# A change to a kernel

A Trainium2 kernel in raw Bass. Each change is traced through the code before it is run; then its result is given, and at the end why.

## The inputs

From the reference program:

~~~python
kernel_name = 'mk_xattn_ffn_d2_seqx_r4_9d0046'
~~~

The reference program's inputs, by name, type and shape:

~~~text
x: float32 [2, 512, 1024]
ctx_4096: float32 [2, 1024, 1024]
L0_xattn_wq: float32 [1024, 1024]
L0_xattn_wk: float32 [256, 1024]
L0_xattn_wv: float32 [256, 1024]
L0_xattn_wo: float32 [1024, 1024]
L0_xattn_ln_w: float32 [1024]
L0_ffn_W_base: float32 [1024, 1024]
L0_ffn_b_base: float32 [1024]
L0_ffn_W_router: float32 [8, 1024]
L0_ffn_A: float32 [8, 16, 1024]
L0_ffn_B: float32 [8, 1024, 16]
L1_xattn_Wq: float32 [1024, 4096]
L1_xattn_Wk: float32 [1024, 512]
L1_xattn_Wv: float32 [1024, 512]
L1_xattn_Wo: float32 [4096, 1024]
L1_ffn_A_w: float32 [512, 1024]
L1_ffn_B_w: float32 [1024, 512]
L1_ffn_Wq_w: float32 [16, 1024]
L1_ffn_keys: float32 [64, 16]
~~~

## The kernel

This version passes the check below. Parts that the changes do not touch are left out, as marked.

~~~python
from contextlib import ExitStack
import concourse.bass as bass
from concourse import mybir
F32 = mybir.dt.float32
F32R = mybir.dt.float32r
ALU = mybir.AluOpType
ACT = mybir.ActivationFunctionType
X = mybir.AxisListType.X
ds = bass.ds
P = 128
B, T, D = 2, 512, 1024
S = 1024
DC = D // P
TT = T // P
H0, KV0, HD0 = 32, 8, 32
R0 = H0 // KV0
H1, KV1, HD1 = 32, 4, 128
R1 = H1 // KV1
S1 = S + T
C0, C1 = S // P, S1 // P
# ... lines 21 to 27 left out
SCALE1 = 1.0 / float(HD1) ** 0.5
# ... lines 29 to 35 left out
G_KV0, G_Q0, G_WO0, G_K1, G_A0, G_BASE, G_B0, G_V1 = 0, 8, 16, 24, 32, 33, 41, 42
G_KV1, G_WO1, G_Z, G_BW = 50, 58, 90, 98
NG = 102
# ... lines 39 to 41 left out
UT = C0 // 2
GT = R0 * UT
# ... lines 44 to 46 left out
A_KV0, A_Q0, A_WO0, A_K1, A_BASE, A_V1, A_KV1, A_WO1, A_BW = 0, 8, 16, 24, 32, 40, 48, 56, 88
F_KV0, F_WO0, F_K1, F_BASE, F_V1, F_KV1, F_WO1, F_BW = 0, 1, 2, 3, 4, 5, 6, 10
V_KV0, V_Q0, V_K1, V_V1, V_KV1 = 0, 8, 16, 24, 32
NACC = 96
# ... lines 51 to 55 left out
STAGE = ([SLOT_C, SLOT_C + 1, SLOT_E, SLOT_E + 1]
         + [SLOT_S, SLOT_S + 1, SLOT_E, SLOT_E + 1, SLOT_V, SLOT_V + 1, SLOT_C, SLOT_C + 1] * 2
         + [SLOT_A + i for i in range(4)] + [SLOT_F + i for i in range(4)])
NST = len(STAGE)
ST_K0, ST_K1, ST_V1, ST_KV1 = 0, 4, 12, 20
PT1 = 3
NPT = 3
NUSED = 4
KVL = 8 * 16
# ... lines 65 to 68 left out
def block_program(nc, x_in, ctxT, w_kv0, w_kv1, wq0, wo0, lnw, wbase, bbase, a0, b0, wr0,
                  wq1, wo1, aw, bw, wr1, keysT, out):
    ctx = ExitStack()
    with ctx:
        def sb(name, shape, dt, stack=ctx):
            return stack.enter_context(nc.sbuf_tensor(name, shape, dt))
        def sem(name):
            return ctx.enter_context(nc.semaphore(name))
        k0s = nc.dram_tensor("k0s", [B, 2, KV0 * HD0, S], F32).ap()
        k1s = nc.dram_tensor("k1s", [B, 2, KV1, P, S1], F32).ap()
        sum0s = nc.dram_tensor("sum0s", [B, KV0, R0 * T], F32).ap()
        inv0s = nc.dram_tensor("inv0s", [B, KV0, R0 * T], F32).ap()
        v1s = nc.dram_tensor("v1s", [B, 2, C1, P, KV1 * HD1], F32).ap()
# ... lines 82 to 119 left out
        nmh, nml = ah[0:R0, 0, :], al[0:R0, 0, :]
# ... lines 121 to 127 left out
        with ExitStack() as part:
            v0h = sb("v0h", [P, C0, KV0 * HD0], F32R, part)
            v0l = sb("v0l", [P, C0, KV0 * HD0], F32R, part)
            with ExitStack() as inner:
                ch = sb("ch", [P, DC, S], F32R, inner)
                cl = sb("cl", [P, DC, S], F32R, inner)
                craw = sb("craw", [P, 2, S], F32, inner)
# ... lines 135 to 144 left out
        with ExitStack() as part:
            e1 = sb("e1", [P, 2 * TT, S1], F32, part)
            ph1 = sb("ph1", [P, PT1, T], F32R, part)
            pl1 = sb("pl1", [P, PT1, T], F32R, part)
            k1h = sb("k1h", [P, S1], F32R, part)
            k1l = sb("k1l", [P, S1], F32R, part)
            v1h = sb("v1h", [P, C1, P], F32R, part)
            v1l = sb("v1l", [P, C1, P], F32R, part)
            q1h = sb("q1h", [P, 2, T], F32R, part)
            q1l = sb("q1l", [P, 2, T], F32R, part)
# ... lines 155 to 167 left out
        ps = ctx.enter_context(nc.psum_tensor("ps", [P, 8, 512], F32))
        TB1 = (3, 4, 5)
        PVB, QB = 6, 7
# ... lines 171 to 182 left out
        ctx_landed = [sem(f"ctx_landed{i}") for i in range(2)]
        ctx_hi = sem("ctx_hi")
        ctx_lo = sem("ctx_lo")
        g_landed = [sem(f"g_landed{i}") for i in range(2)]
        g_hi = sem("g_hi")
        g_lo = sem("g_lo")
# ... lines 189 to 196 left out
        acc_evac = sem("acc_evac")
# ... lines 198 to 203 left out
        xt_lo = sem("xt_lo")
        qt_done = sem("qt_done")
        qt_hi = sem("qt_hi")
# ... lines 207 to 213 stand in the diff
        s0_ready = sem("s0_ready")
        mx0_done = sem("mx0_done")
        nm_turned = sem("nm_turned")
        nm_hi = sem("nm_hi")
# ... lines 218 to 230 left out
        s_ready = sem("s_ready")
        mx_done = sem("mx_done")
        e_done = sem("e_done")
# ... lines 234 to 239 left out
        p_used = sem("p_used")
# ... lines 241 to 253 left out
        def tile1(b, h, j, t):
            return b * NTILE + h * (R1 * TT) + (j * TT + t)
        def chunk1(b, h, j, c):
            return b * NCHUNK + h * (R1 * C1) + (j * C1 + c)
# ... lines 258 to 267 left out
        def item_bank(g, k):
            return SB0 + (g * NI0 + k) % 2
# ... lines 270 to 280 left out
        def early0(n):
            if n < 2 * GT:
                return [(0, n)]
            if n == 2 * GT + 1:
                return [(0, 2 * GT)]
            if n == 2 * GT + 3:
                return [(1, 0)]
            return [(1, n - 2 * GT - 4)] if n > 2 * GT + 4 else []
        def sum0_count(b, g, j):
            return b * (H0 * 8) + (g * R0 + j) // 2 * 16 + 32
        def head1(b, h, j):
# ... lines 292 to 297 stand in the diff
            else:
                eng.wait_ge(g_used, G(b, w_last) + w_extra)
        def stored(b, i):
            slot = STAGE[i]
            return st_done[slot], b * (STAGE.count(slot) * 32) + STAGE[:i + 1].count(slot) * 32
        def wait_slot(eng, b, i):
            if STAGE[i] in STAGE[:i]:
                semaphore, count = stored(b, i)
# ... lines 306 to 311 stand in the diff
                k = slot - SLOT_C
                return craw[:, k, 0:T].bitcast(F32R), craw[:, k, T:2 * T].bitcast(F32R)
            if slot < SLOT_V:
                k = 2 * (slot - SLOT_E)
                return stx[:, k, :], stx[:, k + 1, :]
            if slot < SLOT_A:
                k = 2 * (slot - SLOT_V)
                room = v0l[:, :, :].rearrange("p (s a) n -> p s (a n)", s=4)
                return room[:, k, :], room[:, k + 1, :]
            if slot >= SLOT_F:
                k = slot - SLOT_F
                return e1[:, k, 0:T].bitcast(F32R), e1[:, k, T:2 * T].bitcast(F32R)
            k = 2 * (slot - SLOT_A)
            return act[:, k, :].bitcast(F32R), act[:, k + 1, :].bitcast(F32R)
        @block.sync
        def _(sp):
            def wait(semaphore, value):
                sp.wait_ge(semaphore, value)
                sp.sem_inc(sp_steps, 1)
            sp.dma_start(lnw_sb[:, :], lnw).then_inc(const_dma, 16)
            sp.dma_start(wr0_raw[:, :, :], wr0.rearrange("(c p) e -> p c e", p=P)).then_inc(const_dma, 16)
            sp.dma_start(wr1_raw[:, :, :], wr1.rearrange("(c p) e -> p c e", p=P)).then_inc(const_dma, 16)
            sp.dma_start(keys_sb[:, :], keysT).then_inc(const_dma, 16)
            sp.sem_inc(out_stored, 16)
# ... lines 336 to 343 stand in the diff
                    sp.dma_start(qraw[:, :, :], src).then_inc(q_landed, 16)
                def rows(w, c, lo=0, n=D):
                    return w[c * P:(c + 1) * P, lo:lo + n]
                def wq0_tile(g):
# ... lines 348 to 360 stand in the diff
                def store(i, acc, dst_h, dst_l):
                    wait(acc_evac, b * NACC + (acc + 2))
                    high, low = stage(i)
                    sp.dma_start(dst_h, high.bitcast(F32)).then_inc(st_done[STAGE[i]], 16)
                    sp.dma_start(dst_l, low.bitcast(F32)).then_inc(st_done[STAGE[i]], 16)
                def wait_stores(first, last):
                    for slot in sorted(set(STAGE[first:last])):
                        wait(*stored(b, max(i for i in range(first, last) if STAGE[i] == slot)))
                def k0_dst(part, i):
                    return k0s[ds(b, 1), part, (i // 2) * P:(i // 2 + 1) * P, (i % 2) * T:(i % 2 + 1) * T].rearrange("a p s -> p (a s)")
                def k1_dst(part, h, s0):
# ... lines 372 to 380 left out
                def pack_k(g):
                    for r in range(3):
                        sp.dma_start(kp[r * HD0:(r + 1) * HD0, g % 3, :].bitcast(F32),
                                     k0s[ds(b, 1), r // 2, g * HD0:(g + 1) * HD0, :].rearrange("a p s -> p (a s)")).then_inc(k_packed[g % 2], 16)
# ... lines 385 to 388 left out
                def pack_max(g):
                    wait(mx0_done, item0(b, g, 2 * GT) + (4 if g + 1 < KV0 else 3))
                    for r, row in ((0, nmh), (1, nml)):
                        sp.dma_start(qp[NK0 + r:NK0 + r + 1, g % 2, :, :].bitcast(F32), row.bitcast(F32)).then_inc(m_packed[g % 2], 16)
                def store_sum(g, j):
                    wait(low0_out, head0(b, g, j) + 1)
                    sp.dma_start(sum0s[ds(b, 1), g, j * T:(j + 1) * T], low0[VW - 1:VW, j % 2, :]).then_inc(sum0_stored[j % 2], 16)
                def load_sums(g):
                    wait(sum0_stored[0], sum0_count(b, g, 2))
                    wait(sum0_stored[1], sum0_count(b, g, 3))
                    sp.dma_start(sum0[:, :], sum0s[ds(b, 1), g, :].rearrange("a (p n) -> (a p) n", p=P)).then_inc(sum0_landed, 16)
                def store_inverses(g):
                    wait(inv0_done, b * KV0 + g + 1)
                    sp.dma_start(inv0s[ds(b, 1), g, :].rearrange("a (p n) -> (a p) n", p=P), inv0[:, :]).then_inc(inv0_stored, 16)
                def load_inverses(g):
                    wait(inv0_stored, b * (KV0 * 16) + (g + 1) * 16)
                    if g > 0:
                        wait(act0_done, b * KV0 + g)
                    for j in range(R0):
                        sp.dma_start(rb0[j * HD0:(j + 1) * HD0, :],
                                     inv0s[ds(b, 1), g, j * T:(j + 1) * T].to_broadcast([HD0, T])).then_inc(rb0_landed, 16)
                wait_stores(ST_K0, ST_K1)
                wait(acc_evac, b * NACC + (A_KV0 + 9))
                pack_k(0)
                pack_k(1)
                wait(acc_evac, b * NACC + (A_Q0 + 2))
# ... lines 415 to 417 left out
                wait(acc_evac, b * NACC + (A_Q0 + 3))
# ... lines 419 to 425 left out
                wait(acc_evac, b * NACC + (A_Q0 + 9))
                def next_q(g, j):
                    if g + 2 < KV0:
                        wait(st_ready, tile0(b, g, j, UT - 1) + 1)
                        pack_q(g + 2, j)
                for g in range(KV0):
                    more, later = g + 1 < KV0, g + 2 < KV0
                    if g > 0:
                        next_q(g - 1, 3)
                    if later:
                        if g > 0:
                            wait(st_ready, tile0(b, g, 0, 0))
                        pack_k(g + 2)
                    if g > 0:
                        store_sum(g - 1, 2)
                    next_q(g, 0)
                    if g > 0:
# ... lines 443 to 455 stand in the diff
                    store_sum(g, 1)
                store_sum(KV0 - 1, 2)
                store_sum(KV0 - 1, 3)
                load_sums(KV0 - 1)
                store_inverses(KV0 - 1)
                load_inverses(KV0 - 1)
                wait(pv0_done, tile0(b, KV0 - 1, R0 - 1, UT - 1) + 1)
                load_ctx(1, 0)
                load_ctx(1, 1)
                sp.dma_start(bias_sb[:, :], bbase.rearrange("(a d) -> a d", a=1).to_broadcast([P, D])).then_inc(bias_landed, 16)
# ... lines 466 to 471 left out
                for c in range(1, DC):
                    load_g(G_K1 + c, rows(w_kv1, c, 0, 512), 512)
                load_g(G_A0, a0.rearrange("(c p) n -> p c n", p=P))
                load_g(G_BASE, rows(wbase, 0))
                for i in range(8):
                    store(ST_K1 + i, A_K1 + i, k1_dst(0, i // 2, (i % 2) * T), k1_dst(1, i // 2, (i % 2) * T))
                    if i == 3:
                        load_g(G_BASE + 1, rows(wbase, 1))
                for c in range(2, DC):
                    load_g(G_BASE + c, rows(wbase, c))
                load_g(G_B0, b0)
                for c in range(DC):
# ... lines 484 to 534 stand in the diff
            sp.wait_ge(out_stored, B * (TT * 16) + 16)
        @block.tensor
        def _(pe):
# ... lines 538 to 542 left out
            pe.sem_inc(p_used, NUSED)
            pe.sem_inc(qt_done, 1)
            pe.wait_ge(const_ready, 3)
            for b in range(B):
                def wait_acc(n):
                    pe.wait_ge(acc_evac, b * NACC + (n + 1))
                def gemm(w0, extra, acc, chunks, before=None):
                    n = len(chunks)
                    for c in range(n):
                        s = (w0 + c) % 2
                        for wait in chunks[c][0]:
                            wait()
                        pe.wait_ge(g_lo, G(b, w0 + c) + extra)
# ... lines 556 to 565 left out
                def evacuated(n, extra=0):
                    def wait(k):
                        pe.wait_ge(acc_evac, b * NACC + extra + (n + k + 2))
                    return wait
# ... lines 570 to 577 left out
                def ctx_chunk(pas, c):
                    return [lambda: pe.wait_ge(ctx_lo, b * (2 * DC) + (pas * DC + c + 1))]
# ... lines 580 to 590 left out
                def split_x(p):
                    def wait(c):
                        pe.wait_ge(xt_lo, b * (4 * DC) + (p * DC + c + 1))
                    return wait
# ... lines 595 to 606 left out
                def turn_max0(g):
                    pe.wait_ge(mx0_done, item0(b, g, 2 * GT) + 1)
# ... lines 609 to 611 left out
                    tr.then_inc(nm_turned, 1)
# ... lines 613 to 618 left out
                for g in range(KV0):
                    pe.wait_ge(g_lo, G(b, G_Q0 + g))
# ... lines 621 to 626 left out
                            mm.then_inc(g_used, 1)
                        if g >= 2:
                            stream0(early0((g - 2) * DC + c))
# ... lines 630 to 637 stand in the diff
                    if cs[-1] == DC - 1:
                        mm.then_inc(qt_done, 1)
                def transpose_p(bank, e, c, exps):
# ... lines 641 to 645 left out
                def broadcast_rinv(bank, src, ready, count, u):
# ... lines 647 to 650 left out
                def scores0(g, j, u):
# ... lines 652 to 654 left out
                    pe.wait_ge(exp0_done, n + GT + 1)
# ... lines 656 to 660 left out
                def pv0(g, j, u):
# ... lines 662 to 668 left out
                    else:
                        pe.wait_ge(exp0_done, tile0(b, g, j, u) + (GT + 3))
# ... lines 671 to 718 left out
                pe.wait_ge(g_lo, G(b, G_A0))
# ... lines 720 to 747 left out
                def kv1_bank(c, s, k):
                    if k < 4:
                        w = slice(k * P, (k + 1) * P)
                        return [(ps[:, k, :], gh[:, s, w], gl[:, s, w], xh[:, c, :], xl[:, c, :], True, True)]
                    w = slice((k - 4) * P, (k - 3) * P)
# ... lines 753 to 760 stand in the diff
                        w = slice(t * P, (t + 1) * P)
                        for k in range(3):
                            m = slice(k * 512, (k + 1) * 512)
                            mm = mm3(ps[:, s_bank(j, t) + k, :], q1h[:, j % 2, w], q1l[:, j % 2, w], k1h[:, m], k1l[:, m], True, True)
# ... lines 765 to 803 stand in the diff
                                broadcast_rinv(QB, lambda i: rinv[:, j % 2, i, 0:1].to_broadcast([P, P]), rinv_done, unit1(b, h, j) + 1, unit1(b, h, j))
                    for step in pending:
                        pv1(*step)
                    def output1_read(k):
                        if k == PVB:
                            pe.wait_ge(act_done, unit1(b, h, R1 - 1) + 2)
                    gemm(G_WO1, h * DC, A_WO1, [(split_act(X_WO1 + c, h * R1), ring_bank) for c in range(R1)], output1_read)
                transpose_x(3)
                router(3)
                for c in range(DC):
                    s = (G_Z + c) % 2
                    pe.wait_ge(g_lo, G(b, G_Z + c))
# ... lines 816 to 834 left out
        def _(sc):
            def hi(o, i, scale=1.0):
                return sc.activation(o, i, ACT.Copy, scale=scale)
            sc.sem_inc(e_done, 2)
            sc.sem_inc(rb_done, 1)
            sc.sem_inc(exp0_done, GT + 2)
            sc.wait_ge(const_dma, 16 * 4)
            sc.wait_ge(dve_c, 3)
            hi(wrh[:, :, RC0:RC0 + E0], wr0_raw[:, :, :]).then_inc(const_hi, 1)
            hi(wrh[:, :, 0:RD1], wr1_raw[:, :, :]).then_inc(const_hi, 1)
            for b in range(B):
                def g_split(w, extra=0, slots=0):
                    sc.wait_ge(g_landed[w % 2], b * (NG * 8) + slots + (w // 2 + 1) * 16)
                    sc.wait_ge(g_used, G(b, w - 2) + extra)
                    n = cols_of(w)
                    hi(gh[:, w % 2, 0:n], graw[:, w % 2, 0:n]).then_inc(g_hi, 1)
                def q_split(u):
                    sc.wait_ge(q_landed, u * 16 + 16)
                    sc.wait_ge(qt_done, u + 1)
                    hi(qwh[:, :, :], qraw[:, :, :]).then_inc(q_hi, 1)
                def a_split(c, w, extra=0):
                    sc.wait_ge(g_used, G(b, w - 2) + extra)
                    hi(ah[:, c % 2, :], act[:, c, :]).then_inc(a_hi, 1)
                def evac(k, o, phase, w_last):
                    wait_bank(sc, b, phase, k, w_last)
                    hi(o, ps[:, k, :]).then_inc(ev_hi, 1)
                def xt_split(p):
                    for c in range(DC):
                        sc.wait_ge(xt_ready, b * (4 * DC) + (p * DC + c + 1))
                        hi(xh[:, c, :], ps[:, c, :], lnw_sb[:, c:c + 1] if p == 0 else 1.0).then_inc(xt_hi, 1)
                def ctx_split(pas, c):
                    sc.wait_ge(ctx_landed[c % 2], b * (2 * DC * 8) + (pas * DC // 2 + c // 2 + 1) * 16)
                    hi(ch[:, c, :], craw[:, c % 2, :]).then_inc(ctx_hi, 1)
                for c in range(DC):
                    g_split(G_KV0 + c)
                    ctx_split(0, c)
                g_split(G_Q0)
                for k in range(8):
# ... lines 873 to 889 stand in the diff
                def exp0(g, j, u):
                    n = tile0(b, g, j, u)
                    k = st_bank(u)
                    s = ps[:, k:k + 2, :].rearrange("p a n -> p (a n)")
                    sc.wait_ge(st_ready, n + 1)
                    if u < UT - 1:
# ... lines 896 to 899 left out
                        if m >= RP0:
                            last = m - RP0
                            sc.wait_ge(pv0_done, b * NT0 + (last // (UT - 1) * UT + last % (UT - 1) + 1))
                        sc.activation(ph0[:, m % RP0, :], s, ACT.Exp).then_inc(exp0_done, 1)
                    else:
                        if g * R0 + j >= 2:
                            sc.wait_ge(pv0_done, tile0(b, g, j, u) - 2 * UT + 1)
                        sc.activation(ex[:, j % 2, :], s, ACT.Exp).then_inc(exp0_done, 1)
                def low_out0(g, j):
                    sc.wait_ge(pv0_done, tile0(b, g, j, UT - 1) + 1)
                    sc.wait_ge(sum0_stored[j % 2], sum0_count(b, g, j) - 16)
                    sc.copy(low0[VR:VW, j % 2, :], ps[VR:VW, OB0[j % 2], :]).then_inc(low0_out, 1)
                def p_split(n, bank, o, slot, slots):
                    sc.wait_ge(t_ready, n + 1)
                    sc.wait_ge(p_used, n + (1 + NUSED - slots))
                    hi(o[:, slot, :], ps[:, bank, :]).then_inc(p_hi, 1)
                def copy_rb(u, o, bank):
                    sc.wait_ge(rb_ready, u + 1)
                    sc.wait_ge(act_done, u + 1)
# ... lines 919 to 931 stand in the diff
                low_out0(KV0 - 1, R0 - 1)
                for c in range(2, DC):
                    g_split(G_WO0 + c)
# ... lines 935 to 956 left out
                sc.wait_ge(*stored(b, ST_K1))
# ... lines 958 to 962 left out
                    wait_slot(sc, b, ST_V1 + k)
                    evac(k, stage(ST_V1 + k)[0], F_V1, G_V1 + 7)
                g_split(G_KV1 + 1)
# ... lines 966 to 971 stand in the diff
                for h in range(KV1):
                    def exp1(j, t):
                        sc.wait_ge(mx_done, tile1(b, h, j, t) + 1)
                        k = s_bank(j, t)
                        sc.activation(e1[:, (j % 2) * TT + t, :], ps[:, k:k + 3, :].rearrange("p a n -> p (a n)"),
# ... lines 977 to 998 stand in the diff
                            if j == R1 - 1 and t < 2:
                                g_split(G_WO1 + t, h * DC, h * (DC * 8))
                                sc.wait_ge(act_done, unit1(b, h, t) + 2)
                                a_split(t, G_WO1 + t, h * DC)
                    for c in range(2, R1):
                        g_split(G_WO1 + c, h * DC, h * (DC * 8))
                        sc.wait_ge(act_done, unit1(b, h, c) + 2)
                        a_split(c, G_WO1 + c, h * DC)
# ... lines 1007 to 1026 left out
        def _(po):
            po.sem_inc(g_lo, 2)
            po.sem_inc(q_lo, 1)
            po.sem_inc(lo0_pool, NACC)
# ... lines 1031 to 1035 left out
            for b in range(B):
                def lo(o, i, h):
                    return po.tensor_tensor(o, i, h.bitcast(F32), ALU.subtract)
                def g_split(w, extra=0):
                    po.wait_ge(g_hi, b * NG + extra + (w + 1))
                    n = cols_of(w)
                    s = w % 2
                    lo(gl[:, s, 0:n], graw[:, s, 0:n], gh[:, s, 0:n]).then_inc(g_lo, 1)
                def q_split(u):
                    po.wait_ge(q_hi, u + 1)
                    lo(qwl[:, :, :], qraw[:, :, :], qwh[:, :, :]).then_inc(q_lo, 1)
# ... lines 1047 to 1049 left out
                def ctx_split(pas, c):
                    po.wait_ge(ctx_hi, b * (2 * DC) + (pas * DC + c + 1))
                    lo(cl[:, c, :], craw[:, c % 2, :], ch[:, c, :]).then_inc(ctx_lo, 1)
# ... lines 1053 to 1057 left out
                def lay_values(g):
# ... lines 1059 to 1064 left out
                    po.tensor_tensor(vx[:, g % 2, :, 0:HD0], v0h[:, C0 - 2:C0, own].bitcast(F32), v0l[:, C0 - 2:C0, own].bitcast(F32), ALU.add).then_inc(vw_ready, 1)
# ... lines 1066 to 1069 left out
                po.wait_ge(g_lo, G(b, G_Q0 + 3))
# ... lines 1071 to 1082 left out
                def lo0(g, j, u):
                    n = split0(g, j, u)
                    po.wait_ge(exp0_done, tile0(b, g, j, u) + (GT + 3))
                    lo(pl0[:, n % RP0, :], e0[:, n % RE0, :], ph0[:, n % RP0, :]).then_inc(lo0_pool, 1)
# ... lines 1087 to 1089 left out
                for g in range(KV0):
                    for j in range(R0):
                        for u in range(UT - 1):
# ... lines 1093 to 1099 stand in the diff
                    g_split(G_WO0 + c)
                    ctx_split(1, c - 2)
                ctx_split(1, 6)
# ... lines 1103 to 1112 left out
                add.then_inc(bias_added, 1)
                for w in range(G_A0, G_KV1 + 8):
                    g_split(w)
# ... lines 1116 to 1123 stand in the diff
                g_split(G_Z + 1)
                inv_root(4)
                for w in range(G_Z + 2, NG):
                    g_split(w)
        @block.vector
        def _(v):
            v.sem_inc(p_lo, NPT)
            v.sem_inc(acc_evac, 1)
            v.sem_inc(act_done, 1)
            v.sem_inc(qt_lo, 1)
# ... lines 1134 to 1146 left out
            for b in range(B):
# ... lines 1148 to 1153 left out
                def lo(o, i, h):
# ... lines 1155 to 1191 left out
                def evac(k, i, o, h):
                    v.wait_ge(ev_hi, b * NEV + (i + 1))
                    lo(o, ps[:, k, :], h).then_inc(acc_evac, 1)
                def add_banks(phase, w_last, ph_extra=0, w_extra=0):
                    for k in range(8):
                        wait_bank(v, b, phase, k, w_last, ph_extra, w_extra)
                        xs = x[:, k // 2, (k % 2) * 512:(k % 2 + 1) * 512]
                        v.tensor_tensor(xs, ps[:, k, :], xs, ALU.add).then_inc(acc_evac, 1)
                def added(n):
                    v.wait_ge(acc_evac, b * NACC + (n + 1))
                def a_split(c, i, extra=0):
                    v.wait_ge(a_hi, b * NA + extra + (i + 1))
                    lo(al[:, c % 2, :], act[:, c, :], ah[:, c % 2, :]).then_inc(a_lo, 1)
# ... lines 1205 to 1213 left out
                def max0(g, k):
                    j, t, half = k // (2 * TT), k // 2 % TT, k % 2
                    v.wait_ge(s0_ready, b * (2 * NT0) + (g * 2 * GT + k + 1))
                    v.tensor_reduce(half0[:, t, j, half:half + 1], ps[:, item_bank(g, k), :], X, ALU.max).then_inc(mx0_done, 1)
                def join_max0(g):
                    v.wait_ge(mx0_done, item0(b, g, 2 * GT) + 2)
# ... lines 1220 to 1225 stand in the diff
                    for g, k in items:
                        if k < 2 * GT:
                            if k == 1 and g > 0:
                                split_max0(g - 1)
                            max0(g, k)
                        if k == 2 * GT - 1:
                            join_max0(g)
                        if k == 2 * GT and g == KV0 - 1:
                            split_max0(g)
                for g in range(KV0):
                    v.wait_ge(ev_hi, b * NEV + (V_Q0 + g + 1))
                    scaled_lo(ql[:, g, :], ps[:, g, :], SCALE0, qh[:, g, :]).then_inc(acc_evac, 1)
# ... lines 1238 to 1240 left out
                def q_evac(i, j, o, scale, h):
                    v.wait_ge(qt_hi, i + 1)
                    scaled_lo(o, ps[:, q_bank(j), :], scale, h).then_inc(qt_lo, 1)
                def p_split(n, bank, o, h, slot):
                    v.wait_ge(p_hi, n + 1)
                    lo(o[:, slot, :], ps[:, bank, :], h[:, slot, :]).then_inc(p_lo, 1)
# ... lines 1247 to 1249 left out
                def scale_out(u, o, rb, n):
                    v.wait_ge(p_used, n + (1 + NUSED))
                    v.wait_ge(rb_done, u + 2)
                    v.tensor_tensor(o, ps[:, PVB, :], rb, ALU.mult).then_inc(act_done, 1)
                def fold0(g, j):
                    v.wait_ge(low0_out, head0(b, g, j) + 1)
                    v.tensor_tensor(act[j * HD0:(j + 1) * HD0, g, :], ps[0:HD0, OB0[j % 2], :], low0[VR:VR + HD0, j % 2, :],
                                    ALU.add).then_inc(o0_free, 1)
                def invert0(g):
                    v.wait_ge(sum0_landed, b * (KV0 * 16) + (g + 1) * 16)
                    v.reciprocal(inv0[:, :], sum0[:, :]).then_inc(inv0_done, 1)
                for g in range(KV0):
                    for i in range(GT):
# ... lines 1263 to 1274 stand in the diff
                invert0(KV0 - 1)
                for c in range(2, DC):
                    a_split(c, X_WO0 + c)
# ... lines 1278 to 1319 left out
                for k in range(8):
                    evac(k, V_KV1 + k, *reversed(stage(ST_KV1 + k)))
                for h in range(KV1):
                    def max1(j, t):
# ... lines 1324 to 1333 stand in the diff
                            if j < R1 - 1:
                                max1(j + 1, t)
                            if t == 0:
                                invert(u, rinv[:, j % 2, :, 0], rs[:, j % 2, :, 0], tile1(b, h, j, TT - 1) + 3)
                            for i in range(3):
                                p_split(chunk1(b, h, j, 3 * t + i), TB1[i % NPT], pl1, ph1, i % PT1)
                                if t == 0 and i == 0 and j > 0:
# ... lines 1341 to 1347 stand in the diff
                        a_split(c, X_WO1 + c, h * R1)
                    add_banks(F_WO1, G_WO1 + 7, h * 7, h * DC)
                added(A_WO1 + 8 * KV1)
# ... lines 1351 to 1425 left out
~~~

## The check

Each version is built for the chip and then run in the instruction-level simulator with its race detector on. The run must end, and the outputs must be finite and agree with the reference within bounds. A version can fail by a data race, a semaphore race, a deadlock, NaN or inf, wrong values, a read of memory that it has not written, or a refusal by the build. The simulator fills memory that was never written with NaN and refuses most reads of bytes that still belong to an earlier tile.

## Change 1, to the kernel above

~~~diff
--- before.py
+++ after.py
@@ -207,7 +207,8 @@
         qt_lo = sem("qt_lo")
         q_packed = [[sem(f"q_packed{i}{j}") for j in range(R0)] for i in range(2)]
         k_packed = [sem(f"k_packed{i}") for i in range(2)]
-        kv_landed = sem("kv_landed")
+        k1_landed = sem("k1_landed")
+        v1_landed = sem("v1_landed")
         m_packed = [sem(f"m_packed{i}") for i in range(2)]
         vw_ready = sem("vw_ready")
         ones_laid = sem("ones_laid")
@@ -292,6 +293,8 @@
             return b * H1 + h * R1 + j
         ROUTER, ROUTED, LOW0, GATE0, ZB0, GATE1 = 0, 5, 6, 7, 1, (0, 5, 6, 7)
         NLN, NFP, NFA, NFD = 5, 6, 4, 11
+        def projects(h, j):
+            return h * R1 + j + 2 < H1 and not (h > 0 and j == 0)
         def wait_bank(eng, b, phase, k, w_last, ph_extra=0, w_extra=0):
             if k < 7:
                 eng.wait_ge(acc_done, b * NDONE + ph_extra + (phase * 7 + k + 1))
@@ -306,6 +309,8 @@
                 eng.wait_ge(semaphore, count - 32)
         def stage(i):
             slot = STAGE[i]
+            if i == ST_KV1:
+                return k1h[:, S:S1], k1l[:, S:S1]
             if slot < SLOT_C:
                 return sgh[:, slot - SLOT_S, :], sgl[:, slot - SLOT_S, :]
             if slot < SLOT_E:
@@ -336,8 +341,8 @@
             for i in range(2):
                 sp.sem_inc(sum0_stored[i], 16)
             for b in range(B):
-                def load_g(w, src, cols=D, extra=0):
-                    wait(g_lo, b * NG + extra + (w + 1))
+                def load_g(w, src, cols=D, extra=0, of=b):
+                    wait(g_lo, of * NG + extra + (w + 1))
                     sp.dma_start(graw[:, w % 2, 0:cols], src).then_inc(g_landed[w % 2], 16)
                 def load_q(u, src):
                     wait(q_lo, u + 1)
@@ -348,13 +353,14 @@
                     return wq0.rearrange("(c p) n -> p c n", p=P)[:, :, ds(g * P, P)]
                 def wq1_tile(n):
                     return wq1.rearrange("(c p) n -> p c n", p=P)[:, :, ds(n * P, P)]
-                def load_ctx(pas, c):
+                def load_ctx(pas, c, of=b):
                     if c >= 2:
-                        wait(ctx_lo, b * (2 * DC) + (pas * DC + c - 1))
-                    sp.dma_start(craw[:, c % 2, :], ctxT[ds(b, 1), c * P:(c + 1) * P, :].rearrange("a p s -> p (a s)")).then_inc(ctx_landed[c % 2], 16)
+                        wait(ctx_lo, of * (2 * DC) + (pas * DC + c - 1))
+                    sp.dma_start(craw[:, c % 2, :], ctxT[ds(of, 1), c * P:(c + 1) * P, :].rearrange("a p s -> p (a s)")).then_inc(ctx_landed[c % 2], 16)
                 for c in range(DC):
-                    load_g(G_KV0 + c, rows(w_kv0, c, 0, 512), 512)
-                    load_ctx(0, c)
+                    if b == 0 or c >= 2:
+                        load_g(G_KV0 + c, rows(w_kv0, c, 0, 512), 512)
+                        load_ctx(0, c)
                     if c == 1:
                         wait(out_stored, b * (TT * 16) + 16)
                         sp.dma_start(x[:, :, :], x_in[ds(b, 1)].rearrange("a (t p) d -> p (a t) d", p=P)).then_inc(x_landed, 16)
@@ -443,13 +449,14 @@
                         store_sum(g - 1, 3)
                         load_sums(g - 1)
                     next_q(g, 1)
+                    store_sum(g, 0)
                     if g > 0:
                         store_inverses(g - 1)
-                        load_inverses(g - 1)
-                    store_sum(g, 0)
                     if more:
                         pack_max(g + 1)
-                    else:
+                    if g > 0:
+                        load_inverses(g - 1)
+                    if not more:
                         load_g(G_WO0 + 2, rows(wo0, 2))
                         load_g(G_WO0 + 3, rows(wo0, 3))
                     next_q(g, 2)
@@ -484,51 +491,61 @@
                     load_g(G_V1 + c, rows(w_kv1, c, 512, 512), 512)
                 def load_k1(h, lo, hi):
                     for part, dst in ((0, k1h), (1, k1l)):
-                        sp.dma_start(dst[:, lo:hi].bitcast(F32), k1s[ds(b, 1), part, ds(h, 1), :, lo:hi].rearrange("a h p s -> p (a h s)")).then_inc(kv_landed, 16)
+                        sp.dma_start(dst[:, lo:hi].bitcast(F32), k1s[ds(b, 1), part, ds(h, 1), :, lo:hi].rearrange("a h p s -> p (a h s)")).then_inc(k1_landed, 16)
                 def load_v1(h, lo, hi):
                     for part, dst in ((0, v1h), (1, v1l)):
-                        sp.dma_start(dst[:, lo:hi, :].bitcast(F32), v1s[ds(b, 1), part, lo:hi, :, ds(h * HD1, HD1)].rearrange("a c p n -> p (a c) n")).then_inc(kv_landed, 16)
+                        sp.dma_start(dst[:, lo:hi, :].bitcast(F32), v1s[ds(b, 1), part, lo:hi, :, ds(h * HD1, HD1)].rearrange("a c p n -> p (a c) n")).then_inc(v1_landed, 16)
+                load_q(head1(b, 0, 0), wq1_tile(0))
                 load_g(G_KV1, rows(w_kv1, 0))
                 load_g(G_KV1 + 1, rows(w_kv1, 1))
                 for i in range(8):
                     store(ST_V1 + i, A_V1 + i, v1_dst(0, i), v1_dst(1, i))
                 load_g(G_KV1 + 2, rows(w_kv1, 2))
                 load_g(G_KV1 + 3, rows(w_kv1, 3))
-                load_q(head1(b, 0, 0), wq1_tile(0))
                 wait_stores(ST_V1, ST_KV1)
                 load_k1(0, 0, S)
                 load_v1(0, 0, C0)
                 for c in range(4, DC):
                     load_g(G_KV1 + c, rows(w_kv1, c))
-                for i in range(8):
+                load_q(head1(b, 0, 1), wq1_tile(1))
+                for i in range(1, 8):
                     if i < 4:
                         store(ST_KV1 + i, A_KV1 + i, k1_dst(0, i, S), k1_dst(1, i, S))
                     else:
                         store(ST_KV1 + i, A_KV1 + i, v1_dst(0, C0 + i - 4), v1_dst(1, C0 + i - 4))
-                wait(*stored(b, ST_KV1))
-                load_k1(0, S, S1)
-                wait_stores(ST_KV1, NST)
+                wait_stores(ST_KV1 + 1, NST)
                 load_v1(0, C0, C1)
-                def head_weights(h, more):
-                    for j in range(1, R1):
+                def load_head(h, j):
+                    if h * R1 + j < H1:
                         load_q(head1(b, h, j), wq1_tile(h * R1 + j))
-                    for c in range(DC):
-                        if c == 4 and more:
-                            load_q(head1(b, h + 1, 0), wq1_tile((h + 1) * R1))
-                            wait(s_ready, tile1(b, h + 1, 0, 0))
-                            load_k1(h + 1, 0, S)
-                            load_k1(h + 1, S, S1)
-                            wait(p_used, chunk1(b, h + 1, 0, 0) + NUSED)
-                            load_v1(h + 1, 0, C0)
-                            load_v1(h + 1, C0, C1)
-                        load_g(G_WO1 + c, wo1[ds(h * (R1 * HD1) + c * P, P), :], extra=h * DC)
-                for h in range(KV1 - 1):
-                    head_weights(h, True)
-                head_weights(KV1 - 1, False)
+                def load_wo1(h, c):
+                    load_g(G_WO1 + c, wo1[ds(h * (R1 * HD1) + c * P, P), :], extra=h * DC)
+                for h in range(KV1):
+                    load_wo1(h, 0)
+                    load_wo1(h, 1)
+                    for j in range(2, R1 + 2):
+                        load_head(h, j)
+                    if h + 1 < KV1:
+                        wait(s_ready, tile1(b, h + 1, 0, 0))
+                        load_k1(h + 1, 0, S)
+                        load_k1(h + 1, S, S1)
+                    for c in range(2, 4):
+                        load_wo1(h, c)
+                    if h + 1 < KV1:
+                        wait(p_used, chunk1(b, h + 1, 0, 0) + NUSED)
+                        load_v1(h + 1, 0, C0)
+                        load_v1(h + 1, C0, C1)
+                    for c in range(4, DC):
+                        load_wo1(h, c)
                 for c in range(DC):
                     load_g(G_Z + c, rows(aw, c, 0, N1), N1)
                 for c in range(ZB):
                     load_g(G_BW + c, rows(bw, c))
+                if b + 1 < B:
+                    wait(p_used, chunk1(b, KV1 - 1, R1 - 1, C1 - 1) + (1 + NUSED))
+                    for c in range(2):
+                        load_g(G_KV0 + c, rows(w_kv0, c, 0, 512), 512, 0, b + 1)
+                        load_ctx(0, c, b + 1)
                 for t in range(TT):
                     wait(acc_evac, b * NACC + (A_BW + 2 * t + 3))
                     sp.dma_start(out[ds(b, 1), t * P:(t + 1) * P].rearrange("a p d -> p (a d)"), x[:, t, :]).then_inc(out_stored, 16)
@@ -630,8 +647,9 @@
                 def q_project(h, j, cs):
                     if cs[0] == 0:
                         pe.wait_ge(q_lo, head1(b, h, j) + 2)
-                        pe.wait_ge(qt_lo, head1(b, h, j) + 1)
-                        if j >= 3:
+                        if h > 0 or j > 1:
+                            pe.wait_ge(qt_lo, head1(b, h, j) + 1)
+                        if h > 0 or j >= 3:
                             pe.wait_ge(rb_done, unit1(b, h, j) - 1)
                     for c in cs:
                         mm = mm3(ps[:, q_bank(j), :], qwh[:, c, :], qwl[:, c, :], xh[:, c, :], xl[:, c, :], c == 0, c == DC - 1)
@@ -753,8 +771,14 @@
                     return [(ps[:, k, :], xh[:, c, w], xl[:, c, w], gh[:, s, 512:], gl[:, s, 512:], True, True)]
                 gemm(G_KV1, 0, A_KV1, [([], kv1_bank)] * DC, split_x(2))
                 for h in range(KV1):
+                    def emptied1(k):
+                        pe.wait_ge(acc_evac, b * NACC + (h - 1) * 8 + (A_WO1 + k + 2))
                     def scores1(j, t):
                         a = tile1(b, h, j, t)
+                        if j == 0 and t < 2:
+                            emptied1(3 * t + 2)
+                        if j == 0 and t == 0:
+                            pe.wait_ge(k1_landed, b * (14 * 16) + (2 + 4 * h) * 16)
                         pe.wait_ge(e_done, a + (2 if j > 0 else 1))
                         if t == 0:
                             pe.wait_ge(qt_lo, head1(b, h, j) + 2)
@@ -765,39 +789,49 @@
                         mm.then_inc(s_ready, 1)
                     def pv1(j, c):
                         if c == 0:
+                            if j == 0:
+                                pe.wait_ge(v1_landed, (b * KV1 + h + 1) * 64)
+                                emptied1(PVB)
                             pe.wait_ge(act_done, unit1(b, h, j) + 1)
                         pe.wait_ge(p_lo, chunk1(b, h, j, c) + (1 + NPT))
                         mm3(ps[:, PVB, :], v1h[:, c, :], v1l[:, c, :], ph1[:, c % PT1, :], pl1[:, c % PT1, :],
                             c == 0, c == C1 - 1).then_inc(p_used, 1)
-                    pe.wait_ge(acc_evac, b * NACC + h * 8 + (A_WO1 - 3))
-                    q_project(h, 0, list(range(DC)))
-                    pe.wait_ge(kv_landed, b * (KV1 * KVL) + h * KVL + KVL)
-                    pe.wait_ge(acc_evac, b * NACC + h * 8 + (A_WO1 + 1))
-                    scores1(0, 0)
-                    scores1(0, 1)
-                    q_project(h, 1, [0, 1])
-                    scores1(0, 2)
-                    q_project(h, 1, [2, 3])
-                    scores1(0, 3)
-                    q_project(h, 1, [4, 5, 6, 7])
+                    if h == 0:
+                        emptied1(TB1[0])
+                        q_project(h, 0, list(range(DC)))
+                        scores1(0, 0)
+                        emptied1(QB)
+                        q_project(h, 1, [0, 1])
+                        scores1(0, 1)
+                        q_project(h, 1, [2, 3])
+                        scores1(0, 2)
+                        q_project(h, 1, [4, 5, 6, 7])
+                        scores1(0, 3)
+                    else:
+                        scores1(0, 0)
+                        scores1(0, 1)
+                        emptied1(QB)
+                        q_project(h, 2, [0, 1, 2, 3])
+                        scores1(0, 2)
+                        q_project(h, 2, [4, 5, 6, 7])
+                        scores1(0, 3)
                     q_steps = [{3: [0, 1], 4: [2], 5: [3], 6: [4, 5], 7: [6], 8: [7]}, {c: [c - 1] for c in range(1, DC + 1)}]
                     pending = []
                     for j in range(R1):
                         for t in range(TT):
-                            ahead = 2 if j == 0 and t == 0 else 0
                             for i in range(3):
-                                if i == ahead and j < R1 - 1:
+                                if i == 0 and j < R1 - 1:
                                     scores1(j + 1, t)
                                 c = 3 * t + i
                                 pe.wait_ge(p_lo, chunk1(b, h, j, c) + 1)
                                 transpose_p(TB1[c % NPT], e1[:, (j % 2) * TT:(j % 2) * TT + TT, :], c, tile1(b, h, j, TT - 1) + 3)
-                                if c in q_steps[j > 0] and j < R1 - 2:
+                                if c in q_steps[j > 0] and projects(h, j):
                                     q_project(h, j + 2, q_steps[j > 0][c])
                                 pending.append((j, c))
                                 while len(pending) > LAG1 or pending[0][0] < j:
                                     pv1(*pending.pop(0))
                             if t == 3:
-                                if j < R1 - 2:
+                                if h * R1 + j + 2 < H1:
                                     pe.wait_ge(qt_lo, head1(b, h, j) + 4)
                                 else:
                                     pe.wait_ge(rb_done, unit1(b, h, j) + 1)
@@ -873,17 +907,12 @@
                     evac(k, stage(ST_K0 + k)[0] if k < 4 else v0h[:, 2 * k - 8:2 * k - 6, :].rearrange("p a n -> p (a n)"), F_KV0, G_KV0 + 7)
                 g_split(G_Q0 + 1)
                 xt_split(0)
-                def split_max0(g):
-                    sc.wait_ge(nm_turned, b * KV0 + g + 1)
-                    hi(nmh, ps[0:R0, item_bank(g, 2 * GT), :]).then_inc(nm_hi, 1)
                 for i in range(ST_K0, ST_K1):
                     sc.wait_ge(*stored(b, i))
                 for g in range(KV0):
                     sc.wait_ge(g_used, G(b, G_Q0 + g))
                     hi(qh[:, g, :], ps[:, g, :], SCALE0).then_inc(ev_hi, 1)
                     g_split(G_Q0 + g + 2)
-                    if g == 5:
-                        split_max0(0)
                 def q_evac(h, j, o, scale):
                     sc.wait_ge(qt_done, head1(b, h, j) + 2)
                     hi(o, ps[:, q_bank(j), :], scale).then_inc(qt_hi, 1)
@@ -919,13 +948,10 @@
                     sc.copy(o, ps[:, bank, :]).then_inc(rb_done, 1)
                 for g in range(KV0):
                     for i in range(GT):
-                        if i == 10 and g + 1 < KV0:
-                            split_max0(g + 1)
                         exp0(g, i // UT, i % UT)
-                        if i == UT - 1 and g > 0:
-                            low_out0(g - 1, R0 - 1)
-                        elif i % UT == UT - 1 and i > UT:
-                            low_out0(g, i // UT - 1)
+                        if i % UT == 0 and g * R0 + i // UT >= 2:
+                            low_out0(*divmod(g * R0 + i // UT - 2, R0))
+                low_out0(KV0 - 1, R0 - 2)
                 for t in range(2):
                     sc.wait_ge(act0_done, b * KV0 + t + 1)
                     a_split(t, G_WO0 + t)
@@ -966,6 +992,7 @@
                 xt_split(2)
                 for c in range(2, DC):
                     g_split(G_KV1 + c)
+                q_split(head1(b, 0, 0))
                 for k in range(8):
                     wait_slot(sc, b, ST_KV1 + k)
                     evac(k, stage(ST_KV1 + k)[0], F_KV1, G_KV1 + 7)
@@ -977,22 +1004,27 @@
                                       ACT.Exp, bias=nmax[:, j % 2, t:t + 1], accum_out=rs[:, j % 2, t, 0:1]).then_inc(e_done, 1)
                     def p_split1(j, c):
                         p_split(chunk1(b, h, j, c), TB1[c % NPT], ph1, c % PT1, PT1)
-                    q_split(head1(b, h, 0))
-                    q_evac(h, 0, q1h[:, 0, :], SCALE1)
-                    q_split(head1(b, h, 1))
-                    for t in range(TT):
-                        exp1(0, t)
-                    q_evac(h, 1, q1h[:, 1, :], SCALE1)
-                    q_split(head1(b, h, 2))
+                    if h == 0:
+                        q_evac(h, 0, q1h[:, 0, :], SCALE1)
+                        q_split(head1(b, h, 1))
+                        for t in range(3):
+                            exp1(0, t)
+                        q_evac(h, 1, q1h[:, 1, :], SCALE1)
+                        exp1(0, 3)
+                        q_split(head1(b, h, 2))
+                    else:
+                        for t in range(TT):
+                            exp1(0, t)
+                        q_evac(h, 2, q1h[:, 0, :], SCALE1)
                     for j in range(R1):
                         for t in range(TT):
                             for i in range(3):
                                 if i == 2 and j < R1 - 1:
                                     exp1(j + 1, t)
                                 p_split1(j, 3 * t + i)
-                                if t == 3 and i == 0 and j < R1 - 3:
+                                if t == 3 and i == 0 and h * R1 + j + 3 < H1:
                                     q_split(head1(b, h, j + 3))
-                            if t == 2 and j < R1 - 2:
+                            if t == 2 and projects(h, j):
                                 q_evac(h, j + 2, q1h[:, j % 2, :], SCALE1)
                             if t == TT - 1:
                                 copy_rb(unit1(b, h, j), rb1[:, :], QB)
@@ -1093,7 +1125,7 @@
                             lo0(g, j, u)
                             if j == 1 and u == 0 and 0 < g < KV0 - 1:
                                 lay_values(g + 1)
-                            if j == 2 and u == 2 and g > 0:
+                            if j == 3 and u == 2 and g > 0:
                                 scale0(g - 1)
                 scale0(KV0 - 1)
                 for c in range(2, DC):
@@ -1116,8 +1148,9 @@
                     if w == G_V1 + 3:
                         inv_root(3)
                 for h in range(KV1):
-                    for j in range(R1):
-                        q_split(head1(b, h, j))
+                    for j in range(0 if h == 0 else 3, R1 + 3):
+                        if h * R1 + j < H1:
+                            q_split(head1(b, h, j))
                     for c in range(R1):
                         g_split(G_WO1 + c, h * DC)
                 g_split(G_Z)
@@ -1220,6 +1253,8 @@
                     v.sem_inc(dve_steps, 1)
                     v.tensor_reduce(nm0[:, :, :], half0[:, :, :, :], X, ALU.max, negate=True).then_inc(nm_found, 1)
                 def split_max0(g):
+                    v.wait_ge(nm_turned, b * KV0 + g + 1)
+                    v.tensor_copy(nmh, ps[0:R0, item_bank(g, 2 * GT), :]).then_inc(nm_hi, 1)
                     v.wait_ge(nm_hi, b * KV0 + g + 1)
                     lo(nml, ps[0:R0, item_bank(g, 2 * GT), :], nmh).then_inc(mx0_done, 1)
                 def stream0(items):
@@ -1263,12 +1298,11 @@
                         if g + 1 < KV0:
                             for items in ahead0(g, i):
                                 stream0(items)
-                        if i == UT - 1 and g > 0:
-                            fold0(g - 1, R0 - 1)
-                        elif i % UT == UT - 1 and i > UT:
-                            fold0(g, i // UT - 1)
-                        if i == 8 and g > 0:
+                        if i % UT == 1 and g * R0 + i // UT >= 2:
+                            fold0(*divmod(g * R0 + i // UT - 2, R0))
+                        if i == 10 and g > 0:
                             invert0(g - 1)
+                fold0(KV0 - 1, R0 - 2)
                 for t in range(2):
                     a_split(t, X_WO0 + t)
                 fold0(KV0 - 1, R0 - 1)
@@ -1324,10 +1358,16 @@
                         v.wait_ge(s_ready, tile1(b, h, j, t) + 1)
                         v.tensor_reduce(nmax[:, j % 2, t:t + 1], ps[:, s_bank(j, t):s_bank(j, t) + 3, :].rearrange("p a n -> p (a n)"), X, ALU.max,
                                         negate=True).then_inc(mx_done, 1)
-                    q_evac(head1(b, h, 0), 0, q1l[:, 0, :], SCALE1, q1h[:, 0, :])
-                    for t in range(TT):
-                        max1(0, t)
-                    q_evac(head1(b, h, 1), 1, q1l[:, 1, :], SCALE1, q1h[:, 1, :])
+                    if h == 0:
+                        q_evac(head1(b, h, 0), 0, q1l[:, 0, :], SCALE1, q1h[:, 0, :])
+                        for t in range(3):
+                            max1(0, t)
+                        q_evac(head1(b, h, 1), 1, q1l[:, 1, :], SCALE1, q1h[:, 1, :])
+                        max1(0, 3)
+                    else:
+                        for t in range(TT):
+                            max1(0, t)
+                        q_evac(head1(b, h, 2), 2, q1l[:, 0, :], SCALE1, q1h[:, 0, :])
                     for j in range(R1):
                         u = unit1(b, h, j)
                         for t in range(TT):
@@ -1341,7 +1381,7 @@
                                     scale_out(u - 1, act[:, j - 1, :], rb1[:, :], chunk1(b, h, j - 1, C1 - 1))
                             if j == R1 - 1 and t < 2:
                                 a_split(t, X_WO1 + t, h * R1)
-                            if t == 2 and j < R1 - 2:
+                            if t == 2 and projects(h, j):
                                 q_evac(head1(b, h, j) + 2, j + 2, q1l[:, j % 2, :], SCALE1, q1h[:, j % 2, :])
                     scale_out(unit1(b, h, R1 - 1), act[:, R1 - 1, :], rb1[:, :], chunk1(b, h, R1 - 1, C1 - 1))
                     for c in range(2, R1):
~~~

### Trace

1. Hunks in order.
- `kv_landed` becomes `k1_landed` and `v1_landed`.
- `projects(h, j)` is new.
- `stage(ST_KV1)` now points at `k1h[:, S:S1]` and `k1l[:, S:S1]`.
- `load_g` and `load_ctx` take `of`; the first two KV0 and context chunks of the next batch are prefetched into `graw` and `craw`.
- `store_sum`, `pack_max` and `load_inverses` are reordered.
- The layer-1 loads on sync are reordered through `load_head` and `load_wo1`.
- PE: waits in `q_project`, new `emptied1`, a split start for h == 0 and h > 0, and `projects` in the j loop.
- Scalar: `split_max0` leaves, `low_out0` is delayed, `q_split` and `q_evac` run across heads.
- Pool: `scale0` moves and the `q_split` ranges change.
- Vector: `split_max0` gains the `nmh` copy, `fold0` is delayed, and `q_evac` is split by head.

2. Do the new landing counts agree? Head 0 issues only `load_k1(0, 0, S)`, which is two DMAs or 32. Heads 1 to 3 issue four each, 64. A batch gives 32 + 192 = 224 = `14 * 16`. PE waits `b * (14 * 16) + (2 + 4 * h) * 16`: 32 at h=0, 96 at h=1, 224 at h=3. `load_v1` gives 64 per head, and the wait is `(b * KV1 + h + 1) * 64`. The counts agree.

3. Who writes `k1h[:, S:S1]` for head 0? `evac(k, stage(ST_KV1 + k)[0], ...)` with k=0 writes the high part, and the vector evac writes the low part. Bank 0 of `kv1_bank` holds key head 0 over 512 columns, the shape of S:S1 (1024 to 1536). The store of i=0 is skipped, and `wait_stores(ST_KV1 + 1, NST)` skips its slot, which is used once (index 20, `SLOT_A`). PE reaches `scores1(0, 0)` after `emptied1(2)`, value 52, so the vector evacs of banks 0 to 2 are complete, and each follows its scalar write through `ev_hi`. This is ordered.

4. Can the prefetch of batch 1 overwrite live data? `craw` may share bytes with layer-1 buffers, but sync first waits `chunk1(b, KV1 - 1, R1 - 1, C1 - 1) + (1 + NUSED)`, hence every `pv1` of the batch. `load_g(0, of=b+1)` waits `g_lo >= (b+1)*102 + 1`; with the initial 2, that is 101 splits in batch 0, so w=100, the last in slot 0, is split. w=1 needs all 102. The `g_landed` parity totals are 51*16 = `NG * 8`. These close on the waits.

5. The bank waits of PE: `emptied1(k)` at h=0 is 50+k. Bank 3 gives 53, the old `A_WO1 - 3`; bank 7 gives 57, the old `A_WO1 + 1`. At h=1 it moves by 8, the count of the head's `add_banks`. These hold. For `q_project(1, 2)`, `rb_done >= 10 - 1 = 9` requires eight copies beyond the initial 1, thus unit 7. That holds as well.

6. Now the stream of query weights through single-buffered `qraw`. R1 = 32/4 = 8. In batch 0, sync issues `load_q` for 0, then 1, then in h=0:
`for j in range(2, R1 + 2): load_head(h, j)`, which is u = 2 to 9.
That makes ten loads, so `q_landed` reaches 160. The load of u = 10 is `load_head(1, 2)`, the first of the h=1 trip.

7. Which consumers need u = 10, and when? Scalar in head 0 runs
`if t == 3 and i == 0 and h * R1 + j + 3 < H1: q_split(head1(b, h, j + 3))`.
At j=0 it splits u=3, at j=4 u=7, and at j=7 it splits u=10, since 10 < 32. `q_split(10)` waits `q_landed >= 176`. Scalar therefore stops inside head 0, after `p_split1(7, 9)` and before `p_split1(7, 10)`.

8. Can sync get to the load of u=10 without scalar? Between load 9 and load 10 sync must pass `wait(s_ready, tile1(b, 1, 0, 0))`, then `load_wo1(0, 2..3)`, then `wait(p_used, chunk1(b, 1, 0, 0) + NUSED)`. The latter counts all `pv1` of head 0, 96 chunks. Chunks 10 and 11 of j=7 need `p_lo`, which needs `p_hi` from `p_split1(7, 10)` and `p_split1(7, 11)`. Scalar issues those only after `q_split(10)`. Sync waits for scalar, and scalar waits for sync.

9. Is there a second tie through Pool? Pool's loop at h=0 is `for j in range(0 if h == 0 else 3, R1 + 3)`: u = 0 to 10, all before `g_split(G_WO1 + c, ...)`. `q_split(10)` on Pool waits `q_hi >= 11`, from scalar's split of u=10. Sync's `load_wo1(0, 2)` waits `g_lo >= 60 + 1 = 61`; with the initial 2, that is 59 splits, so w=58 (`G_WO1 + 0`) must be split by Pool, which still sits at u=10. Sync already stops here, before `p_used`. Cycle: sync needs Pool's split of w=58, Pool needs scalar's `q_hi` for u=10, and scalar needs sync's load of u=10.

10. Might another load feed u=10? `load_q` is called only for (0,0), (0,1) and in `load_head`; wq0 loads of layer 0 precede on other buffers through `load_g`. Nothing else printed in layer 1 increments `q_landed`, and the exact count u*16+16 starting at 16 for u=0 leaves no spare. All three queues execute their waits in program order, so no schedule avoids the cycle.

11. Remaining places, briefly. `split_max0` on Vector reads PSUM and writes `nmh`, legal for that engine; it waits `nm_turned`, and the following `lo` waits `nm_hi`. The `low_out0` and `fold0` indices run 0 to 29 in the loop through `divmod`, then (7, 2) and (7, 3) after it. Sync's `store_sum(g, 0)` now precedes `load_inverses`, in line with the later `low_out0`. No earlier stop appears in the printed lines.

12. The forecast rests on steps 7 to 9: in batch 0, head 0, at j=7, the eleventh query tile is needed by scalar and Pool before sync can issue it. The stop is certain and comes before any output is written, so a deadlock is expected.

Verdict before the run: it deadlocks (chance of passing: 4 in 100).

### Result

The version failed with a data race.

~~~text
RaceCondition: Single-core race (core 0)
WRITE(e1) without proper synchronization with prior op READ(e1) that updates st_done12 to 16, but this WRITE only waited on st_done12 >= 0. The prior op is SDMA packets on HWDGE queue of SP (qSPDynamicHW) engines 0,1,2,3,4,5,6,7,8,9,10,11,12,13,14,15 (#348 on engine 0).
Prior Instruction I-847 :  SP DMACopy out=[dt.float32@v1s_set+524288:[[512, 128], [1, 512]]] in=[dt.float32@e1_set:[[12288, 128], [1, 512]]] queue=qSPDynamicHW mode=Copy oob_is_err=True cce_op=AluOpType.bypass single_packet=False ant_dge_precooked=True  update:S[st_done12]+=16
Current Instruction I-24196 : ACT Activation wait:S[mx_done]>=1 out=[dt.float32@e1_set:[[12288, 128], [1, 1536]], dt.float32@rs_set:[[32, 128], [1, 1]]] in=[dt.float32@ps_set:[[4096, 128], [1, 1536]], dt.float32@nmax_set:[[8, 128], [1, 1]], 1, 0] func=ActivationFunctionType.Exp  update:S[e_done]++1
~~~

## Trying a fix

The prior op is sync's high-half store of `i == 4`: it reads `e1[:, 0, 0:T]`, writes `v1s` at 8*128*512 = 524288, and raises `st_done12` to 16. The current op is scalar's `exp1(0, 0)` at `mx_done` 1, which overwrites that row with no wait on the store. Before, PE's full `kv_landed` count put `wait_stores(ST_KV1, NST)` ahead of every score. Now `k1_landed` needs only `load_k1(0, 0, S)`, issued before those stores. Rows 0 to 3 share the fault, so each first write must wait for its slot's pair, 32 per batch; waiting in scalar keeps the early scores. `act` stays covered by `v1_landed`. Steps 6 to 9 name a second fault, hidden here: tile 10 must be loaded within head 0, so sync's range needs Pool's bounds.

~~~diff
--- before.py
+++ after.py
@@ -524,5 +524,5 @@
                     load_wo1(h, 0)
                     load_wo1(h, 1)
-                    for j in range(2, R1 + 2):
+                    for j in range(2 if h == 0 else 3, R1 + 3):
                         load_head(h, j)
                     if h + 1 < KV1:
@@ -999,4 +999,6 @@
                 for h in range(KV1):
                     def exp1(j, t):
+                        if h == 0 and j == 0:
+                            sc.wait_ge(*stored(b, ST_KV1 + 4 + t))
                         sc.wait_ge(mx_done, tile1(b, h, j, t) + 1)
                         k = s_bank(j, t)
~~~

Each of the first four exponentials waits for both stores of its own row; those stores need only evacuations that precede head 0, so no new cycle arises. Sync now loads tiles 2 to 10, 11 to 18, 19 to 26 and 27 to 31, each once, and the wait for tile 10 needs only the split of tile 9, made at j=6. The remaining risk is another overlap that the old `kv_landed` wait covered in left-out lines, or in the prefetch. Chance of passing: 80 in 100.

The patched version passed the check.

The pass confirms both hunks together; neither was tested alone, so the deadlock is still known only from the recount, and the patched version was not run on a chip. The patch cures both faults. "Keeps the early scores" holds only in part: in each batch `scores1(0, 0)` and `scores1(0, 1)` of head 0 need none of the four rows' stores, but `scores1(0, 2)` and `scores1(0, 3)` wait on `e_done` for `exp1(0, 0)` and `exp1(0, 1)`, which now wait for the stores of rows 0 and 1. "Those stores need only evacuations" is too narrow: sync also passes `load_q(head1(b, 0, 1), wq1_tile(1))`, which needs Pool's split of tile 0.

## Why change 1 failed

A staging row may be overwritten only after both of its stores have finished reading it. Before the change, that order came through PE: the full `kv_landed` total included `load_v1(0, C0, C1)`, issued after `wait_stores(ST_KV1, NST)`. PE's `acc_evac` waits cannot stand in for it, since an evacuation fills the stage and says nothing of the store that reads it.

The Trainium skill's DMA page gives a DMA's completion semaphore as the ordering available, so a chip could also store exponentials as values whenever the DMA is late; timing may hide it (not run).

The trace in hindsight. Step 2's counts are right, but it stopped short: it checked that `k1_landed` and `v1_landed` add up, but not what the removed wait on `kv_landed` had ordered. Correct totals do not show that a split keeps all protection. Step 3 traced only `k1h[:, S:S1]`. No step followed `stage` to `e1[:, k, 0:T]` and set it beside `exp1`.

Step 11's "No earlier stop appears" is therefore false, and step 12 forecasts only the fault that comes later in the run.

The cycle of steps 6 to 10 recounts correctly, and the patched version removes it by loading tile 10 in head 0. The race comes at j = 0, long before that j = 7 wait, so the deadlock itself was never reached in a run.

To carry over. When one landing semaphore is split so that a consumer can start earlier, list every buffer whose release the old full count implied, staging areas being read by stores included, and check for each that a wait, remaining or new, still orders its next write after that release. Here `act` kept such an order through `v1_landed`, and the rows of `e1` needed a new one.
